# A change to a kernel

A Trainium2 kernel in raw Bass. Each change is traced through the code before it is run; then its result is given, and at the end why.

## The inputs

From the reference program:

~~~python
kernel_name = 'mk_seq_preln_d2_jaxref_r4_8c9ef9'
~~~

The reference program's inputs, by name, type and shape:

~~~text
L0_attn_x: float32 [1, 4096, 256]
L0_attn_Wq: float32 [256, 16, 16]
L0_attn_Wk: float32 [256, 16, 16]
L0_attn_Wv: float32 [256, 16, 16]
L0_attn_Wout: float32 [16, 16, 256]
L0_ffn_gate_w: float32 [8, 256]
L0_ffn_gate_b: float32 [8]
L0_ffn_expert_w: float32 [8, 256, 256]
L0_ffn_expert_b: float32 [8, 256]
L1_attn_Wq: float32 [256, 256]
L1_attn_bq: float32 [256]
L1_attn_Wk: float32 [256, 256]
L1_attn_bk: float32 [256]
L1_attn_Wv: float32 [256, 256]
L1_attn_bv: float32 [256]
L1_attn_Wo: float32 [256, 256]
L1_attn_bo: float32 [256]
L1_attn_temperature: float32 []
L1_attn_landmark_idx: int32 [64]
L1_ffn_weight: float32 [256, 256]
~~~

## The kernel

This version passes the check below. Parts that the changes do not touch are left out, as marked.

~~~python
from contextlib import ExitStack
import concourse.bass as bass
from concourse import mybir
F32 = mybir.dt.float32
BF16 = mybir.dt.bfloat16
I32 = mybir.dt.int32
ALU = mybir.AluOpType
ACT = mybir.ActivationFunctionType
AX = mybir.AxisListType.X
P = 128
N = 4096
D = 256
DC = D // P
H = 16
DH = D // H
T = 512
NT = N // T
SUB = T // P
G = 4
NG = H // G
E = 8
# ... lines 22 to 39 left out
        self.eng, self.sem, self.n = eng, sem, 0
# ... lines 41 to 50 left out
def ln_stats(dve, ch, x, st, mv, s_var):
    for s in range(SUB):
        ch.step(dve.bn_stats(st[:, s, :], x[:, s, :]))
    ch.wait()
    for s in range(SUB):
        dve.bn_aggr(mv[:, s, :], st[:, s, :]).then_inc(s_var, 1)
# ... lines 57 to 65 left out
def transpose_tile(pe, ps, bank, xn, ident, s_xn, n_xn, s_ps):
    for s in range(SUB):
        pe.wait_ge(s_xn, n_xn + s + 1)
        for c in range(DC):
            last = pe.transpose(ps[:, bank + c, s * P:(s + 1) * P], xn[:, s, c * P:(c + 1) * P], ident[:, :])
    last.then_inc(s_ps, 1)
def setup(nc, io, k, ps):
    names = ["w_in", "sgn_in", "gate_in", "small_in", "pool", "dve", "id_ok", "tr_ps", "tr_sb", "sgn"]
    with ExitStack() as ctx:
        sem = stage_sems(ctx, nc, "setup", names)
# ... lines 76 to 78 left out
        graw = ctx.enter_context(nc.sbuf_tensor("graw", [E, D], F32))
# ... lines 80 to 86 left out
        with nc.Block() as block:
            @block.sync
            def _(sp):
                for i, (name, _) in enumerate(weights):
# ... lines 91 to 99 left out
            def _(pool):
# ... lines 101 to 112 left out
                ch.link(pool.affine_select(out=k.identb[:, :], in_=z, pattern=[[-1, P]], compare_op=ALU.not_equal,
                                           fill=1.0, base=0, channel_multiplier=1))
                ch.link(pool.affine_select(out=k.mask_kq[:, :], in_=z, pattern=[[1, P]], compare_op=ALU.is_ge,
                                           fill=MASKED, base=0, channel_multiplier=-1))
                ch.link(pool.affine_select(out=k.mask_qk[:, :], in_=z, pattern=[[-1, P]], compare_op=ALU.is_ge,
                                           fill=MASKED, base=0, channel_multiplier=1))
                for tile, pat, rows in ((k.sel, [[-DH, 32]], 64), (k.blk2, [[-DH, G], [0, M]], 64),
# ... lines 120 to 124 left out
                ch.link(pool.affine_select(out=k.blk1[64:96], in_=k.blk1[64:96], pattern=[[-1, G], [0, M]],
# ... lines 126 to 144 left out
            def _(pe):
                pe.wait_ge(sem["id_ok"], 1)
                pe.wait_ge(sem["w_in"], 80)
                for i in range(5):
# ... lines 149 to 153 left out
                    for oc in range(DC):
                        for ic in range(DC):
                            last = pe.transpose(ps[:, 2 * (i % 2) + ic, oc * P:(oc + 1) * P],
                                                src[:, oc, ic * P:(ic + 1) * P], k.ident[:, :])
                    last.then_inc(sem["tr_ps"], 1)
                pe.wait_ge(sem["gate_in"], 16)
                for ic in range(DC):
                    last = pe.transpose(ps[:, 4, ic * E:(ic + 1) * E], graw[:, ic * P:(ic + 1) * P],
                                        k.ident[0:E, 0:E])
                last.then_inc(sem["tr_ps"], 1)
            @block.vector
            def _(dve):
# ... lines 166 to 171 left out
                for i, (_, dst) in enumerate(weights):
# ... lines 173 to 189 left out
def project(nc, io, k, ps, scr):
    names = ["x_in", "w_in", "dve", "pool", "var", "rstd", "xn", "xt_ps", "xt", "qk_ps", "v_ps", "p1", "rest", "p2", "p3",
             "v", "out", "one"]
    with ExitStack() as ctx:
        sb = lambda n, shape, dt=F32: ctx.enter_context(nc.sbuf_tensor(n, shape, dt))
        wsem = stage_sems(ctx, nc, "projw", ["in_", "ones"])
        sem = loop_sems(k.loop_sems, names)
# ... lines 197 to 199 left out
        st = sb("st_a", [P, SUB, 6])
        mv = sb("mv_a", [P, SUB, 2])
        rstd = sb("rstd_a", [P, SUB])
        xt = sb("xt_a", [P, DC, T])
        part = sb("part", [P, 2, 3, DC, T], BF16)
        rest = sb("rest", [P, 4, T])
        v = sb("v_a", [P, SUB, H, 2 * DH])
        with nc.Block() as block:
            @block.sync
            def _(sp):
                for i, name in enumerate(("L0_attn_Wq", "L0_attn_Wk", "L0_attn_Wv")):
                    sp.dma_start(w[:, i], io[name].rearrange("(c p) h e -> p c (h e)", p=P)).then_inc(wsem["in_"], 16)
                sp.wait_ge(wsem["in_"], 48)
            @block.gpsimd
            def _(pool):
                pool.memset(v[:, :, :, DH:2 * DH], 1.0).then_inc(wsem["ones"], 1)
                pool.wait_ge(wsem["ones"], 1)
        with nc.Fori(0, NT) as i:
            with nc.Block() as block:
                @block.sync
                def _(sp):
                    sp.dma_start(x[:], io["L0_attn_x"].rearrange("o (i s p) d -> (o i) p s d", s=SUB, p=P)[i]).then_inc(sem["x_in"], 16)
                    for a, dst in ((0, scr.q), (1, scr.k)):
                        sp.wait_ge(sem["p3"], 2 * (a + 1))
                        sp.wait_ge(sem["p2"], 2 * (a + 1))
                        sp.wait_ge(sem["p1"], 2 * (a + 1))
                        for n in range(3):
                            sp.dma_start(dst.rearrange("a (c p) (i n) -> i a p c n", c=DC, n=T)[i, n],
                                         part[:, a, n]).then_inc(sem["out"], 16)
                    sp.wait_ge(sem["v"], 1)
                    sp.dma_start(scr.v.rearrange("(i s p) n -> i p s n", s=SUB, p=P)[i],
                                 v[:].rearrange("p s h e -> p s (h e)")).then_inc(sem["out"], 16)
                    sp.wait_ge(sem["out"], 16 * 7)
                @block.vector
                def _(dve):
                    ch = Chain(dve, sem["dve"])
                    dve.wait_ge(sem["x_in"], 16)
                    ln_stats(dve, ch, x, st, mv, sem["var"])
                    ln_apply(dve, x, xn, mv, rstd, sem["rstd"], 1, sem["xn"])
                    for o in range(4):
                        a, c = o // DC, o % DC
                        dve.wait_ge(sem["p1"], o + 1)
                        dve.scalar_tensor_tensor(out=rest[:, o, :], in0=ps[:, 2 + o, :], scalar=(DH ** -0.5, 1.0)[a],
                                                 in1=part[:, a, 0, c, :], op0=ALU.mult, op1=ALU.subtract).then_inc(sem["rest"], 1)
                @block.gpsimd
                def _(pool):
                    ch = Chain(pool, sem["pool"])
                    ln_rstd(pool, ch, mv, rstd, k.neghalf, sem["var"], SUB, sem["rstd"])
                    for o in range(4):
                        a, c = o // DC, o % DC
                        pool.wait_ge(sem["rest"], o + 1)
                        pool.tensor_copy(part[:, a, 1, c, :], rest[:, o, :]).then_inc(sem["p2"], 1)
                        pool.wait_ge(sem["p2"], o + 1)
                        pool.tensor_tensor(part[:, a, 2, c, :], rest[:, o, :], part[:, a, 1, c, :],
                                           ALU.subtract).then_inc(sem["p3"], 1)
                @block.tensor
                def _(pe):
                    transpose_tile(pe, ps, 0, xn, k.ident, sem["xn"], 0, sem["xt_ps"])
                    pe.wait_ge(sem["xt"], 1)
                    for o in range(4):
                        a, c = o // DC, o % DC
                        for ic in range(DC):
                            mm = pe.matmul(ps[:, 2 + o, :], w[:, a, ic, c * P:(c + 1) * P], xt[:, ic, :],
                                           start=(ic == 0), stop=(ic == DC - 1))
                        mm.then_inc(sem["qk_ps"], 1)
                    for s in range(SUB):
                        for ic in range(DC):
                            mm = pe.matmul(ps[:, 6 + s // 2, (s % 2) * D:(s % 2 + 1) * D], xt[:, ic, s * P:(s + 1) * P],
                                           w[:, 2, ic, :], start=(ic == 0), stop=(ic == DC - 1))
                    mm.then_inc(sem["v_ps"], 1)
                @block.scalar
                def _(act):
                    act.wait_ge(sem["xt_ps"], 1)
                    act.activation(xt[:, :, :], ps[:, 0:DC, :], ACT.Copy).then_inc(sem["xt"], 1)
                    for o in range(4):
                        a, c = o // DC, o % DC
                        act.wait_ge(sem["qk_ps"], o + 1)
                        act.activation(part[:, a, 0, c, :], ps[:, 2 + o, :], ACT.Copy,
                                       scale=(DH ** -0.5, 1.0)[a]).then_inc(sem["p1"], 1)
                    act.wait_ge(sem["v_ps"], 1)
                    act.activation(v[:, :, :, 0:DH],
                                   ps[:, 6:8, :].rearrange("p b (s h e) -> p (b s) h e", s=2, e=DH), ACT.Copy).then_inc(sem["v"], 1)
            nc.all_engine_barrier(sems_to_clear=cleared(sem))
TILES = [1, 3, 5, 7, 6, 4, 2, 0]
QSLOTS = 4
KROWS = 6 * DH
SROWS = KROWS + 2
QPARTS = (0, 0, 1, 1, 0, 2)
# ... lines 288 to 334 stand in the diff
        return max(0, c - SUB * TILES[n]) * P
    names = [f"k_in{i}" for i in range(NT)] + [f"v_in{i}" for i in range(NT)] + [f"q_in{n}" for n in range(NTL)] + \
            [f"rows_in{n}" for n in range(NTL)] + [f"stored{n}" for n in range(NTL)] + \
            ["scores", "probs", "summed", "max_ps", "max_used", "neg_max", "turned", "out_sb", "dve"]
    with ExitStack() as ctx:
        sb = lambda n, shape, dt=F32: ctx.enter_context(nc.sbuf_tensor(n, shape, dt))
        wsem = stage_sems(ctx, nc, "attnw", ["ones"])
        sem = loop_sems(k.loop_sems, names)
        k_in, v_in = [sem[f"k_in{i}"] for i in range(NT)], [sem[f"v_in{i}"] for i in range(NT)]
        q_in, rows_in, stored = ([sem[f"{x}{n}"] for n in range(NTL)] for x in ("q_in", "rows_in", "stored"))
        kb = sb("kb", [P, G, N], BF16)
        qb = sb("qb", [P, QSLOTS, G, T], BF16)
        vb = sb("vb", [P, N // P, G * 2 * DH])
        pb = sb("pb", [P, 4, 2, T])
        mx = sb("mx", [P, 2, G, SUB, NT])
        nm = sb("nm", [P, G, SUB])
        cb = sb("cb", [P, 2, SUB, G, 2], BF16)
        cr = sb("cr", [2 * G, 2, T], BF16)
        ob = sb("ob", [P, QSLOTS, T])
        AV, RING = 4, 5
        with nc.Block() as block:
            @block.vector
            def _(dve):
                dve.memset(kb[KROWS:SROWS, :, :], 1.0).then_inc(wsem["ones"], 1)
                dve.wait_ge(wsem["ones"], 1)
        with nc.Fori(0, NG) as g:
            with nc.Block() as block:
                @block.sync
                def _(sp):
                    qv = scr.q.rearrange("a (g j d) n -> a g d j n", g=NG, j=G)
                    kv = scr.k.rearrange("a (g j d) n -> a g d j n", g=NG, j=G)
                    vv = scr.v.rearrange("(c p) (g m) -> g p c m", p=P, g=NG)
                    ov = scr.o.rearrange("(g r) n -> g r n", g=NG)
                    def load_q(n):
                        if n >= QSLOTS:
                            sp.wait_ge(sem["scores"], 2 * (last_chunk[n - QSLOTS] + 1))
                        for r, a in enumerate(QPARTS):
                            sp.dma_start(qb[r * DH:(r + 1) * DH, n % QSLOTS],
                                         qv[a, g][:, :, TILES[n] * T:(TILES[n] + 1) * T]).then_inc(q_in[n], 16)
                    def load_k(i):
                        for r, a in enumerate(KPARTS):
                            sp.dma_start(kb[r * DH:(r + 1) * DH, :, i * T:(i + 1) * T],
                                         kv[a, g][:, :, i * T:(i + 1) * T]).then_inc(k_in[i], 16)
                    def load_v(i):
                        sp.dma_start(vb[:, i * SUB:(i + 1) * SUB], vv[g][:, i * SUB:(i + 1) * SUB]).then_inc(v_in[i], 16)
                    def store(n):
                        sp.wait_ge(sem["out_sb"], n + 1)
                        sp.dma_start(ov[g][:, TILES[n] * T:(TILES[n] + 1) * T], ob[:, n % QSLOTS]).then_inc(stored[n], 16)
                    def send_rows(n):
                        sp.wait_ge(sem["turned"], n + 1)
                        for j in range(G):
                            sp.dma_start(qb[KROWS:SROWS, n % QSLOTS, j], cr[2 * j:2 * j + 2, n % 2]).then_inc(rows_in[n], 16)
                    load_q(0)
                    load_k(0)
                    load_k(1)
                    load_q(1)
                    load_v(0)
                    load_v(1)
                    for i in range(2, NT):
                        load_k(i)
                        load_v(i)
                        if i % 2 == 1 and (i + 1) // 2 < QSLOTS:
                            load_q((i + 1) // 2)
                    send_rows(0)
                    for n in range(NTL):
                        if n + 1 < NTL:
                            send_rows(n + 1)
                        if n + QSLOTS < NTL:
                            load_q(n + QSLOTS)
                        store(n)
                    for n in range(NTL):
                        sp.wait_ge(stored[n], 16)
                @block.tensor
                def _(pe):
                    def ring_bank(u):
                        i = ring_no[u]
                        if i >= MAXSLOTS:
                            pe.wait_ge(sem["max_used"], i - MAXSLOTS + 1)
                        return RING + i % MAXSLOTS
                    seen_k = seen_v = 0
                    for st in steps:
# ... lines 416 to 436 stand in the diff
                            for s in range(SUB):
                                mm = pe.matmul(ps[0:2 * G, bank, s * P:(s + 1) * P], cb[:, n % 2, s, :, :].rearrange("p j a -> p (j a)"),
# ... lines 439 to 463 stand in the diff
                            o = off(n, c)
                            while seen_v <= c // SUB:
                                pe.wait_ge(v_in[seen_v], 16)
                                seen_v += 1
                            if c == 0 and n > 0:
                                pe.wait_ge(sem["out_sb"], n)
                            pe.wait_ge(sem["probs"], 2 * q + 2)
                            for j in range(G):
                                mm = pe.matmul(ps[32 * j:32 * j + 32, AV, o:T], vb[:, c, 32 * j:32 * j + 32],
                                               pb[:, 2 * (q % 2) + j // 2, j % 2, o:T],
                                               start=(c == 0), stop=(q == last_chunk[n]), tile_position=(0, 32 * j),
                                               skip_group_check=True)
                            mm.then_inc(sem["summed"], 1)
                @block.scalar
                def _(act):
                    def copy_out(n):
                        act.wait_ge(sem["summed"], last_chunk[n] + 1)
                        if n >= QSLOTS:
                            act.wait_ge(stored[n - QSLOTS], 16)
                        act.activation(ob[:, n % QSLOTS], ps[:, AV, :], ACT.Copy).then_inc(sem["out_sb"], 1)
                    for q, (n, c) in enumerate(chunks):
                        o = off(n, c)
                        for pair in range(2):
                            u = 2 * q + pair
                            act.wait_ge(sem["scores"], u + 1)
                            if q >= 2 and pair == 0:
                                act.wait_ge(sem["summed"], q - 1)
                            act.activation(pb[:, 2 * (q % 2) + pair, :, o:T], ps[:, 2 * pair:2 * pair + 2, o:T],
                                           ACT.Exp).then_inc(sem["probs"], 1)
                        if c == 1 and n > 0:
                            copy_out(n - 1)
                    copy_out(NTL - 1)
                @block.vector
                def _(dve):
                    ch = Chain(dve, sem["dve"])
                    for i, u in enumerate(ring):
                        n = u[1]
                        t = TILES[n]
                        dve.wait_ge(sem["max_ps"], i + 1)
                        bank = RING + i % MAXSLOTS
                        if u[0] == "m":
                            s, b, j = u[2:]
                            width = T if b < t else (s + 1) * P
                            dve.tensor_reduce(mx[:, n % 2, j, s, b:b + 1], ps[:, bank, 0:width], AX, ALU.max)\
                               .then_inc(sem["max_used"], 1)
                            if (s, b, j) == (SUB - 1, t, G - 1):
                                dve.wait_ge(sem["max_used"], i + 1)
                                if n >= 2:
                                    dve.wait_ge(sem["turned"], n - 1)
                                ch.link(dve.tensor_reduce(nm[:, :, :], mx[:, n % 2, :, :, 0:t + 1], AX, ALU.max))
                                nms = nm[:, :, :].rearrange("p j s -> p s j")
                                ch.link(dve.tensor_scalar(cb[:, n % 2, :, :, 0], nms, -1.0, None, ALU.mult))
                                dve.scalar_tensor_tensor(out=cb[:, n % 2, :, :, 1], in0=nms, scalar=-1.0, in1=cb[:, n % 2, :, :, 0],
                                                         op0=ALU.mult, op1=ALU.subtract).then_inc(sem["neg_max"], 1)
                                dve.wait_ge(sem["neg_max"], n + 1)
                        else:
                            if n >= 2:
                                dve.wait_ge(rows_in[n - 2], 16 * G)
                            dve.tensor_copy(cr[:, n % 2, :], ps[0:2 * G, bank, :]).then_inc(sem["turned"], 1)
                            dve.wait_ge(sem["turned"], n + 1)
                            dve.engine_nop().then_inc(sem["max_used"], 1)
            nc.all_engine_barrier(sems_to_clear=cleared(sem))
def mix(nc, io, k, ps, scr):
    XP, TP, GP, EP, LP = 0, 2, 4, 5, 7
    names = ["x_in", "o_in", "den_in", "dve", "pool", "on", "o_ps", "var", "rstd", "xn", "xt_ps", "xt", "gl_ps", "expo",
             "expd", "gate", "gt_ps", "gt", "bias_ps", "e_ps", "e_used", "hot", "l_ps", "xcopy"]
    with ExitStack() as ctx:
        sb = lambda n, shape, dt=F32: ctx.enter_context(nc.sbuf_tensor(n, shape, dt))
        wsem = stage_sems(ctx, nc, "mixw", ["in_", "zero", "lrow", "lt_ps", "lt"])
        sem = loop_sems(k.loop_sems, names)
        wout, we, eb = sb("w_out", [P, DC, D]), sb("w_e", [P, DC, E, D]), sb("e_bias", [E, D])
        o, den = sb("o_c", [P, DC, T]), sb("den_c", [P, DC, T])
        x, x1 = sb("x_c", [P, SUB, D]), sb("x1_c", [P, SUB, D])
        xn, xt = sb("xn_c", [P, SUB, D]), sb("xt_c", [P, DC, T])
        st, mv, rstd = sb("st_c", [P, SUB, 6]), sb("mv_c", [P, SUB, 2]), sb("rstd_c", [P, SUB])
        lg, gm, gs = sb("lg", [P, SUB, E]), sb("gm", [P, SUB]), sb("gs", [P, SUB])
        more, ties = sb("more", [P, SUB, E, E]), sb("ties", [P, SUB, E, E])
        rank, ex, gate = sb("rank", [P, SUB, E]), sb("ex", [P, SUB, E]), sb("gate", [P, SUB, E])
        gt = sb("gt", [E, T])
        hot, tok = sb("hot", [P, SUB, M]), k.tok
        lx = sb("lx", [M, D])
        with nc.Block() as block:
            @block.sync
            def _(sp):
                sp.dma_start(wout[:], io["L0_attn_Wout"].rearrange("(c h) e n -> (h e) c n", c=DC)).then_inc(wsem["in_"], 16)
                for e in range(E):
                    sp.dma_start(we[:, :, e], io["L0_ffn_expert_w"][e].rearrange("(c p) n -> p c n", p=P)).then_inc(wsem["in_"], 16)
                sp.dma_start(eb[:], io["L0_ffn_expert_b"]).then_inc(wsem["in_"], 16)
                sp.wait_ge(wsem["in_"], 16 * (E + 2))
            @block.vector
            def _(dve):
                dve.memset(hot[:], 0.0).then_inc(wsem["zero"], 1)
            @block.tensor
            def _(pe):
                pe.wait_ge(wsem["zero"], 1)
                pe.matmul(ps[0:M, LP, 0:D], hot[:, 0, :], hot[:].rearrange("p s m -> p (s m)"), start=True, stop=True).then_inc(wsem["lrow"], 1)
                pe.wait_ge(wsem["lrow"], 1)
        with nc.Fori(0, NT) as i:
            with nc.Block() as block:
                @block.sync
                def _(sp):
                    ov = scr.o.rearrange("(c h two e) (i n) -> i two c h e n", c=DC, two=2, e=DH, n=T)
                    for c in range(DC):
                        sp.dma_start(den[:, c], ov[i, 1, c]).then_inc(sem["den_in"], 16)
                        sp.dma_start(o[:, c], ov[i, 0, c]).then_inc(sem["o_in"], 16)
                    sp.dma_start(x[:], io["L0_attn_x"].rearrange("o (i s p) d -> (o i) p s d", s=SUB, p=P)[i]).then_inc(sem["x_in"], 16)
                @block.tensor
                def _(pe):
                    pe.wait_ge(sem["on"], 1)
                    for s in range(SUB):
                        for c in range(DC):
                            mm = pe.matmul(ps[:, XP + s // 2, (s % 2) * D:(s % 2 + 1) * D], o[:, c, s * P:(s + 1) * P],
                                           wout[:, c, :], start=(c == 0), stop=(c == DC - 1))
                        mm.then_inc(sem["o_ps"], 1)
                    transpose_tile(pe, ps, TP, xn, k.ident, sem["xn"], 0, sem["xt_ps"])
# ... lines 579 to 611 left out
                def _(dve):
# ... lines 613 to 622 left out
                    ln_stats(dve, ch, x1, st, mv, sem["var"])
# ... lines 624 to 656 left out
                    ln_stats(dve, ch, x1, st, mv, sem["var"])
# ... lines 658 to 660 left out
                    dve.tensor_scalar(tok[:], tok[:], float(T), None, ALU.add).then_inc(sem["hot"], 1)
# ... lines 662 to 670 left out
                def _(act):
# ... lines 672 to 678 left out
                    act.activation(k.xn3t[:, :, bass.ds(i * T, T)], ps[:, TP:TP + DC, :], ACT.Copy).then_inc(sem["xt"], 1)
# ... lines 680 to 694 left out
def landmark_operands(nc, io, k, ps, la, lk, scr):
    with ExitStack() as ctx:
        sb = lambda n, shape, dt=F32: ctx.enter_context(nc.sbuf_tensor(n, shape, dt))
        sem = stage_sems(ctx, nc, "lm", ["dve", "act", "l_ps", "lk", "sq", "n_ps", "ready", "w_ps", "w", "out"])
        sq, sql = sb("sq_la", [64, G, G * M]), sb("sq_lk", [64, G, M])
        wm = sb("wm", [M, H, M])
        laf = la[:].rearrange("p g j m -> p g (j m)")
        with nc.Block() as block:
            @block.tensor
            def _(pe):
# ... lines 705 to 710 left out
                pe.matmul(ps[NROW:NROW + 32, 1, 0:G * M], k.sel[:, :], sql[:].rearrange("p g m -> p (g m)"), start=True, stop=True,
# ... lines 712 to 716 left out
                pe.wait_ge(sem["ready"], 1)
                for g in range(G):
# ... lines 719 to 722 left out
            def _(dve):
                ch = Chain(dve, sem["dve"])
                ch.step(dve.memset(lk[OROW:LROWS], 1.0))
                for g in range(G):
                    ch.step(dve.tensor_copy(la[NROW:NROW + 32, g], k.blk1[NROW:NROW + 32]))
                dve.wait_ge(sem["l_ps"], 1)
                for g in range(G):
# ... lines 730 to 732 left out
                for g in range(G):
                    ch.step(dve.tensor_tensor(la[0:64, g], bc(lk[0:64, g, :], 1, [64, G, M]), k.blk2[:], ALU.mult))
# ... lines 735 to 738 left out
                ch.step(dve.tensor_copy(lk[NROW:NROW + 32], ps[NROW:NROW + 32, 1, 0:G * M].rearrange("p (g m) -> p g m", g=G)))
                ch.link(dve.tensor_copy(laf[OROW:LROWS].rearrange("p (b g) m -> p b (g m)", b=2), ps[OROW:LROWS, 2:4, :]))
                dve.engine_nop().then_inc(sem["ready"], 1)
# ... lines 742 to 754 left out
def invert(nc, io, k, ps, scr, winv):
    with ExitStack() as ctx:
        sb = lambda n, shape, dt=F32: ctx.enter_context(nc.sbuf_tensor(n, shape, dt))
        wsem = stage_sems(ctx, nc, "invw", ["in_", "zero", "done", "out", "back"])
        sem = stage_sems(ctx, nc, "inv", ["dve", "piv", "swept"])
# ... lines 760 to 772 left out
        with nc.Block() as block:
# ... lines 774 to 780 left out
            def _(dve):
# ... lines 782 to 796 left out
                dve.engine_nop().then_inc(wsem["done"], 1)
            @block.sync
            def _(sp):
                sp.wait_ge(wsem["done"], 1)
# ... lines 801 to 806 left out
def rows_of(k, i):
    return k.xn3t[:, :, bass.ds(i * T, T)]
def operand_pe(pe, k, ps, w, xt, sq, sem, NB):
# ... lines 810 to 814 left out
    for g in range(G):
        mm = pe.matmul(ps[32 * g:32 * g + 32, NB, :], k.sel[:, :], sq[:, g, :], start=True, stop=True,
                       tile_position=(0, 32 * g), skip_group_check=True)
# ... lines 818 to 836 left out
def keys(nc, io, k, ps, a, xt, sq, zt, acc):
    with ExitStack() as ctx:
        sb = lambda n, shape, dt=F32: ctx.enter_context(nc.sbuf_tensor(n, shape, dt))
        wsem = stage_sems(ctx, nc, "keysw", ["zero", "z_ps"])
        sem = loop_sems(k.loop_sems, OPERAND + ["xt_in", "v_ps", "v", "c_ps", "clamp", "phi", "z_ps", "acc"])
        v = sb("v_e", [P, SUB, D])
        cl, phi = sb("cl_e", [P, 2, H * M]), sb("phi_e", [P, 2, H * M])
        with nc.Block() as block:
# ... lines 845 to 849 left out
            def _(pe):
                pe.wait_ge(wsem["zero"], 2)
                for b in range(2):
                    mm = pe.matmul(ps[:, 6 + b, :], acc[:, 0:P], acc[:, 0:T], start=True, stop=True)
                mm.then_inc(wsem["z_ps"], 1)
                pe.wait_ge(wsem["z_ps"], 1)
        with nc.Fori(0, NT) as i:
            with nc.Block() as block:
# ... lines 858 to 861 left out
                def _(pe):
# ... lines 863 to 873 left out
                    for s in range(SUB + 1):
                        if s < SUB:
                            if s >= 2:
                                pe.wait_ge(sem["clamp"], s - 1)
                            for g in range(G):
# ... lines 879 to 882 left out
                        if s > 0:
# ... lines 884 to 886 left out
                            for b in range(2):
                                mm = pe.matmul(ps[:, 6 + b, :], v[:, s - 1, b * P:(b + 1) * P], phi[:, (s - 1) % 2, b * T:(b + 1) * T],
# ... lines 889 to 922 left out
        sem = stage_sems(ctx, nc, "solve", ["zt", "s_ps", "z_ps", "z", "y_ps", "y"])
# ... lines 924 to 955 left out
def landmarks(nc, io, k, ps, scr):
    with ExitStack() as ctx:
        sb = lambda n, shape, dt=F32: ctx.enter_context(nc.sbuf_tensor(n, shape, dt))
        winv = sb("winv", [P, PAIRS, P])
        with ExitStack() as inner:
            lk = inner.enter_context(nc.sbuf_tensor("lk", [P, G, M], F32))
            landmark_operands(nc, io, k, ps, k.la, lk, scr)
            invert(nc, io, k, ps, scr, winv)
        a, xt, sq = sb("a_keys", [P, G, T]), sb("xt_keys", [P, DC, T]), sb("sq_keys", [64, G, T])
        zt, acc = sb("zt", [P, DC, T]), sb("acc", [P, H * M])
        keys(nc, io, k, ps, a, xt, sq, zt, acc)
        solve(nc, io, k, ps, winv, zt, acc)
def queries(nc, io, k, ps, out):
    with ExitStack() as ctx:
        sb = lambda n, shape, dt=F32: ctx.enter_context(nc.sbuf_tensor(n, shape, dt))
        wsem = stage_sems(ctx, nc, "qryw", ["one"])
        sem = loop_sems(k.loop_sems, OPERAND + ["xt_in", "c_ps", "clamp", "phi", "n_ps", "on", "dve", "pool", "xb", "o_ps", "var",
                                             "rstd", "xn", "xt_ps", "xt", "f_ps", "res", "out"])
        a, xt, sq = sb("a_q", [P, G, T]), sb("xt_q", [P, DC, T]), sb("sq_q", [64, G, T])
        cl, phi = sb("cl_q", [P, 2, T]), sb("phi_q", [P, PAIRS, T])
        nr, ot = sb("nr_q", [P, DC, T]), sb("ot_q", [P, DC, T])
        xb, x3, xn, x4 = (sb(f"{n}_q", [P, SUB, D]) for n in ("xb", "x3", "xn", "x4"))
        st, mv, rstd = sb("st_q", [P, SUB, 6]), sb("mv_q", [P, SUB, 2]), sb("rstd_q", [P, SUB])
        xt4 = sb("xt4_q", [P, DC, T])
# ... lines 980 to 984 left out
        with nc.Fori(0, NT) as i:
            with nc.Block() as block:
# ... lines 987 to 1024 left out
                def _(dve):
# ... lines 1026 to 1042 left out
                    ln_stats(dve, ch, x3, st, mv, sem["var"])
# ... lines 1044 to 1063 left out
def build(nc, io, out, stages=("project", "attend", "mix", "landmarks", "queries")):
    scr = Names()
    scr.q = nc.dram_tensor("q_parts", (3, D, N), BF16, kind="Internal").ap()
    scr.k = nc.dram_tensor("k_parts", (3, D, N), BF16, kind="Internal").ap()
    scr.v = nc.dram_tensor("v_ones", (N, H * 2 * DH), F32, kind="Internal").ap()
    scr.o = nc.dram_tensor("attn_sums", (H * 2 * DH, N), F32, kind="Internal").ap()
    scr.w = nc.dram_tensor("kernel_matrix", (H, M, M), F32, kind="Internal").ap()
    scr.wi = nc.dram_tensor("kernel_inverse", (H, M, M), F32, kind="Internal").ap()
    with ExitStack() as ctx:
        sb = lambda n, shape, dt=F32: ctx.enter_context(nc.sbuf_tensor(n, shape, dt))
        ps = ctx.enter_context(nc.psum_tensor("ps", [P, 8, T], F32))
# ... lines 1075 to 1083 left out
        k.ident, k.identb = sb("ident", [P, P]), sb("identb", [P, P], BF16)
        k.mask_kq, k.mask_qk = sb("mask_kq", [P, P], BF16), sb("mask_qk", [P, P], BF16)
# ... lines 1086 to 1089 left out
        k.blk2 = sb("blk2", [64, G, M])
        k.blk1 = sb("blk1", [P, G, M])
        k.headmask = sb("headmask", [P, 8, M])
        k.regi = sb("regi", [M, M])
        k.before = sb("before", [P, E, E])
# ... lines 1095 to 1107 left out
        if "landmarks" in stages:
            k.la, k.y = sb("la", [P, G, G, M]), sb("y", [P, PAIRS, 2, 32])
# ... lines 1110 to 1116 left out
def kernel(**inputs):
# ... lines 1118 to 1123 left out
    for name in _INS:
# ... lines 1125 to 1128 left out
        io[name] = nc.dram_tensor(f"in_{name}", a.shape, _mybir.dt.from_np(a.dtype), kind="ExternalInput").ap()
    out = nc.dram_tensor("out_x", (1, N, D), F32, kind="ExternalOutput").ap()
# ... lines 1131 to 1133 left out
~~~

## The check

Each version is built for the chip and then run in the instruction-level simulator with its race detector on. The run must end, and the outputs must be finite and agree with the reference within bounds. A version can fail by a data race, a semaphore race, a deadlock, NaN or inf, wrong values, a read of memory that it has not written, or a refusal by the build. The simulator fills memory that was never written with NaN and refuses most reads of bytes that still belong to an earlier tile. The race detector takes semaphore waits and drains, with what follows from them, as order. Queue order serves between TensorE's matmuls and transposes, except in the row-tile case below; on another engine it does not order a compute instruction's write after an earlier compute instruction's read, whatever the distance. It also counts as data races, when nothing orders them, two engines on one PSUM bank and 32-partition quadrant, reads included; two matmuls from different row tiles of one tiling mode into one bank and quadrant; and two Pool instructions in which different Q7 cores both read or both write the same 16 partitions, the cores being counted from each operand's start partition. A wait on an engine's compute instruction covers its earlier compute instructions. Most reads of SBUF or PSUM bytes last written under another tensor's name are refused, padding included.

## Change 1, to the kernel above

~~~diff
--- before.py
+++ after.py
@@ -288,47 +288,80 @@
 KPARTS = (0, 1, 0, 1, 2, 0)
 MAXSLOTS = 3
 def attend_schedule():
-    max_steps = [[("m", n, s, b) for s in range(SUB) for b in range(t + 1)] for n, t in enumerate(TILES)]
-    flat = [(n, st) for n, steps in enumerate(max_steps) for st in steps]
-    out, at, turned = [], 0, 0
-    def advance(k, upto):
-        nonlocal at
-        while k > 0 and at < len(flat) and flat[at][0] <= upto:
-            out.append(flat[at][1])
-            at += 1
-            k -= 1
-    def done(n):
-        return at >= sum(len(s) for s in max_steps[:n + 1])
+    HOP, ROWS_IN, LOAD, COPY = 0.15, 2.5, 2.5, 0.6
+    never = 1e9
     chunks = [(n, c) for n, t in enumerate(TILES) for c in range(SUB * (t + 1))]
-    advance(len(flat), 0)
-    pending = None
-    for i, (n, c) in enumerate(chunks):
-        if c == 0:
-            advance(len(flat), n)
-            while turned <= n:
-                out.append(("t", turned))
-                turned += 1
-        out.append(("s", n, c))
-        if pending:
-            out.append(("a", *pending))
-        pending = (n, c)
-        advance(1, n + QSLOTS - 1)
-        if turned < len(TILES) and turned == n + 1 and done(turned) and c == SUB * (TILES[n] + 1) - 3:
-            out.append(("t", turned))
-            turned += 1
-    out.append(("a", *pending))
-    return out
+    last = [chunks.index((n, SUB * (t + 1) - 1)) for n, t in enumerate(TILES)]
+    maxima = [(n, s, b, j) for n, t in enumerate(TILES) for s in range(SUB) for b in range(t + 1) for j in range(G)]
+    order = []
+    pe = act = dve = copied = 0.0
+    exp_end, scores_end, summed, ring_end, max_end, rows = [], [], [], [], {}, {}
+    at = {"a": 0, "t": 0, "s": 0, "m": 0}
+    def width(n, c):
+        return T - P * max(0, c - SUB * TILES[n])
+    def ring_free():
+        return ring_end[-MAXSLOTS] + HOP if len(ring_end) >= MAXSLOTS else 0.0
+    while at["s"] < 2 * len(chunks) or at["a"] < len(chunks):
+        ready = {}
+        if at["a"] < len(chunks) and at["s"] >= 2 * at["a"] + 2:
+            ready["a"] = exp_end[2 * at["a"] + 1] + HOP
+            if chunks[at["a"]][1] == 0:
+                ready["a"] = max(ready["a"], copied + HOP)
+        if at["t"] in max_end:
+            ready["t"] = max(max_end[at["t"]] + HOP, ring_free())
+        if at["s"] < 2 * len(chunks):
+            q = at["s"] // 2
+            n, c = chunks[q]
+            if at["a"] >= q - 1 and (c > 0 or n in rows):
+                ready["s"] = max(rows[n], exp_end[at["s"] - 2] + HOP if at["s"] >= 2 else 0.0)
+        if at["m"] < len(maxima):
+            n = maxima[at["m"]][0]
+            load = scores_end[2 * last[n - QSLOTS] + 1] + LOAD if n >= QSLOTS and len(scores_end) > 2 * last[n - QSLOTS] + 1 else \
+                never if n >= QSLOTS else 0.0
+            if load < never:
+                ready["m"] = max(load, ring_free())
+        kind = min(ready, key=lambda x: (max(pe, ready[x]), "atsm".index(x)))
+        start = max(pe, ready[kind])
+        i = at[kind]
+        at[kind] += 1
+        if kind == "a":
+            n, c = chunks[i]
+            pe = start + width(n, c) * 4 / 2400
+            summed.append(pe)
+            if i == last[n]:
+                act = copied = max(act, pe + HOP) + COPY
+            order.append(("a", n, c))
+        elif kind == "t":
+            pe = start + 0.24
+            dve = max(dve, pe + HOP) + 0.62
+            ring_end.append(dve)
+            rows[i] = dve + ROWS_IN
+            order.append(("t", i))
+        elif kind == "s":
+            q = i // 2
+            n, c = chunks[q]
+            pe = start + 2 * width(n, c) / 2400 + (0.11 if c >= SUB * TILES[n] else 0.0)
+            scores_end.append(pe)
+            act = max(act, pe + HOP, summed[q - 2] + HOP if q >= 2 else 0.0) + 2 * width(n, c) / 1200 + 0.1
+            exp_end.append(act)
+            order.append(("s", n, c, i % 2))
+        else:
+            n, s, b, j = maxima[i]
+            w = T if b < TILES[n] else (s + 1) * P
+            pe = start + w / 2400 + (0.06 if b == TILES[n] else 0.0)
+            dve = max(dve, pe + HOP) + w / 960 + 0.08
+            ring_end.append(dve)
+            if (s, b, j) == (SUB - 1, TILES[n], G - 1):
+                dve += 0.45
+                max_end[n] = dve
+            order.append(("m", n, s, b, j))
+    return order
 def attend(nc, io, k, ps, scr):
     steps = attend_schedule()
     chunks = [(n, c) for n, t in enumerate(TILES) for c in range(SUB * (t + 1))]
     chunk_no = {nc_: i for i, nc_ in enumerate(chunks)}
     last_chunk = [chunk_no[(n, SUB * (t + 1) - 1)] for n, t in enumerate(TILES)]
-    ring = []
-    for st in steps:
-        if st[0] == "m":
-            ring += [(*st, j) for j in range(G)]
-        elif st[0] == "t":
-            ring.append(st)
+    ring = [st for st in steps if st[0] in "mt"]
     ring_no = {u: i for i, u in enumerate(ring)}
     NTL = len(TILES)
     def off(n, c):
@@ -416,21 +449,20 @@
                         n = st[1]
                         t = TILES[n]
                         if st[0] == "m":
-                            s, b = st[2], st[3]
-                            if s == 0 and b == 0:
+                            s, b, j = st[2:]
+                            if (s, b, j) == (0, 0, 0):
                                 pe.wait_ge(q_in[n], 16 * len(QPARTS))
                             while seen_k <= b:
                                 pe.wait_ge(k_in[seen_k], 16 * len(KPARTS))
                                 seen_k += 1
                             width = T if b < t else (s + 1) * P
-                            for j in range(G):
-                                bank = ring_bank((*st, j))
-                                mm = pe.matmul(ps[:, bank, 0:width], qb[0:KROWS, n % QSLOTS, j, s * P:(s + 1) * P],
-                                               kb[0:KROWS, j, b * T:b * T + width], start=True, stop=(b < t))
-                                if b == t:
-                                    mm = pe.matmul(ps[:, bank, s * P:width], k.identb[:, :], k.mask_qk[:, :],
-                                                   start=False, stop=True)
-                                mm.then_inc(sem["max_ps"], 1)
+                            bank = ring_bank(st)
+                            mm = pe.matmul(ps[:, bank, 0:width], qb[0:KROWS, n % QSLOTS, j, s * P:(s + 1) * P],
+                                           kb[0:KROWS, j, b * T:b * T + width], start=True, stop=(b < t))
+                            if b == t:
+                                mm = pe.matmul(ps[:, bank, s * P:width], k.identb[:, :], k.mask_qk[:, :],
+                                               start=False, stop=True)
+                            mm.then_inc(sem["max_ps"], 1)
                         elif st[0] == "t":
                             pe.wait_ge(sem["neg_max"], n + 1)
                             bank = ring_bank(st)
@@ -439,25 +471,21 @@
                                                k.identb[:, :], start=True, stop=True)
                             mm.then_inc(sem["max_ps"], 1)
                         elif st[0] == "s":
-                            c = st[2]
-                            q = chunk_no[(n, c)]
+                            c, pair = st[2:]
+                            u = 2 * chunk_no[(n, c)] + pair
                             o = off(n, c)
-                            if c == 0:
+                            if c == 0 and pair == 0:
                                 pe.wait_ge(rows_in[n], 16 * G)
+                            if u >= 2:
+                                pe.wait_ge(sem["probs"], u - 1)
                             diagonal = c >= SUB * t
-                            for pair in range(2):
-                                u = 2 * q + pair
-                                if u >= 2:
-                                    pe.wait_ge(sem["probs"], u - 1)
-                                for hh in range(2):
-                                    j = 2 * pair + hh
-                                    bank = 2 * pair + hh
-                                    mm = pe.matmul(ps[:, bank, o:T], kb[0:SROWS, j, c * P:(c + 1) * P],
-                                                   qb[0:SROWS, n % QSLOTS, j, o:T], start=True, stop=not diagonal)
-                                    if diagonal:
-                                        mm = pe.matmul(ps[:, bank, o:o + P], k.identb[:, :], k.mask_kq[:, :],
-                                                       start=False, stop=True)
-                                mm.then_inc(sem["scores"], 1)
+                            for j in (2 * pair, 2 * pair + 1):
+                                mm = pe.matmul(ps[:, j, o:T], kb[0:SROWS, j, c * P:(c + 1) * P],
+                                               qb[0:SROWS, n % QSLOTS, j, o:T], start=True, stop=not diagonal)
+                                if diagonal:
+                                    mm = pe.matmul(ps[:, j, o:o + P], k.identb[:, :], k.mask_kq[:, :],
+                                                   start=False, stop=True)
+                            mm.then_inc(sem["scores"], 1)
                         else:
                             c = st[2]
                             q = chunk_no[(n, c)]
~~~

### Trace

1. The diff, in its order.
 - `attend_schedule` is rewritten. A list scheduler with a timing model (`HOP`, `LOAD`, `COPY`) now emits `("s", n, c, pair)`, `("m", n, s, b, j)`, `("t", n)` and `("a", n, c)`.
 - `ring` becomes a filter of the steps; it touches `ring_no`, PSUM banks 5 to 7 and `max_ps`/`max_used`.
 - The PE "m" branch does one `j` per step; it touches `qb`, `kb` and `k.identb`.
 - The PE "s" branch does one pair per step; it touches PSUM banks 0 to 3, `probs`, `scores` and `rows_in`.
 - The "a" branch, and the Activation, Vector and SP blocks, are untouched.

2. Ring numbering. `ring = [st for st in steps if st[0] in "mt"]` gives 5-tuples for "m" and 2-tuples for "t". Vector reads `n = u[1]` and `s, b, j = u[2:]`, which fits. PE calls `ring_bank(st)` with the same tuple, so bank `5 + i % 3` agrees on both sides. `max_ps` rises once per entry on PE. On Vector `max_used` rises once per entry, through the reduce or the `engine_nop`. For i = 3 PE waits for `max_used` 1, which frees bank 5. The counts are consistent.

3. The "m" branch. For tile 0 (t = 1), trips run s = 0..3, b = 0..1, j = 0..3, 32 entries. `q_in` is waited at (0, 0, 0), the tile's first entry, since `maxima` is emitted in list order. The last, (3, 1, 3), has width 512 and a mask over columns 384..511. Operands are those of the removed inner loop. No fault here.

4. Could Vector and the ring wait on themselves? At a tile's last maximum with n >= 2 Vector waits `turned` n-1, which it raises itself at "t" n-2. The scheduler makes "t" ready at `max_end + HOP`, and ties favour "t" over "m". Tile n-1 alone has at least 16 maxima after that point, and 64 or more for the early ones, so "t" n-2 precedes the last maximum of tile n. That suspicion closes.

5. The "s" branch. For pair 0 of the first chunk `rows_in[n]` is waited. For u = 2 PE waits `probs` 1, which says banks 0 and 1 have been read by exp 0; for u = 3, `probs` 2 covers banks 2 and 3. `scores` rises once per pair, so after step u it holds u+1, the value Activation awaits. The last is u = 287 (144 chunks). Data ordering matches the removed code.

6. The order of "a" against "s". In the removed schedule, each chunk's whole "s" was appended before the pending "a", so `a(n, 0)` came after both pairs of `s(n, 1)`. Does the new schedule keep that? The code that depends on it is on Activation:
 `if c == 1 and n > 0: copy_out(n - 1)`
 It stands after the `for pair in range(2)` loop. So `out_sb` reaches n only after both exps of chunk (n, 1), each behind `act.wait_ge(sem["scores"], u + 1)`. On PE, `a(n, 0)` begins with `if c == 0 and n > 0: pe.wait_ge(sem["out_sb"], n)`. Hence both pairs of `s(n, 1)` must precede `a(n, 0)` on PE.

7. What the scheduler knows of this. On the last "a" of a tile it sets `act = copied = max(act, pe + HOP) + COPY`, modelling the copy as issued right behind that sum, not after chunk (n, 1). For `a(n, 0)` it requires only `at["s"] >= 2 * at["a"] + 2`, its own chunk's pairs, and a ready time of at least `copied + HOP`.

8. Tile 1, by index. Tile 0 has t = 1 and chunks q = 0..7. Tile 1 starts at q = 8, with (1, 1) at q = 9. The relevant ready times:
 - a 7 (last sum of tile 0): `exp_end[15] + HOP`; its c is 7, so no `copied` term applies.
 - s 17 (second pair of q = 8): `max(rows[1], exp_end[15] + HOP)`, never earlier than a 7.
 Ties go by `"atsm".index`, "a" first, so a 7 is emitted before s 17. Therefore `copied` is folded into `act` before s 17's exp is added, and `exp_end[17]` exceeds `copied`.

9. Next, a 8, which is `a(1, 0)`. Its ready time is `max(exp_end[17] + HOP, copied + HOP)` = `exp_end[17] + HOP`. Step s 19, the second pair of (1, 1), has ready `max(rows[1], exp_end[17] + HOP)`, which is equal or later. Could PE being late reverse this? The key is `max(pe, ready[x])`, the same `pe` for both, so the outcome is at worst a tie, and "a" wins it. Could s 19 have been emitted before a 8 became eligible? Eligibility needs `at["s"] >= 18`, reached on emitting s 17; s 18 and s 19 come later. So a 8 precedes s 19 whatever the modelled durations.

10. Run that on the engines. PE reaches `a(1, 0)` and waits `out_sb` >= 1. Activation has finished the exps of q = 8. For q = 9 pair 0 it waits `summed` 8, which a 7 supplies, and `scores` 19 if s 18 was issued. For pair 1 it waits `scores` >= 20. The 20th increment belongs to s 19, behind the blocked "a" on PE. If s 18 was not issued, it stops one pair earlier. `copy_out(0)` is behind that wait, and it alone (for n = 1) raises `out_sb` to 1. The final `copy_out(NTL - 1)` is later still. The Trainium skill's account of these engines as independent instruction streams that meet only through semaphores offers no way out: each waits for the other's later instruction.

11. Remaining places. SP's `store(0)` also waits `out_sb` 1, and `load_q(5)` stands behind it, so SP stops too. Nothing outside PE and Activation can raise `out_sb` or `scores`. Does anything fail before tile 1's first sum? Tile 0 has n = 0, so its first sum has no `out_sb` wait, and step 5's waits guard its banks. `pb` reuse is guarded by the `summed` wait at q >= 2. No earlier race appears in the changed lines.

12. Weighing. The circular wait follows from the tie rule and equal ready times, so it is fixed in the instruction order of the first group, tile 1. The forecast is a hang: PE on `out_sb` 1, Activation on `scores`.

Verdict before the run: it deadlocks (chance of passing: 3 in 100).

### Result

The version deadlocked.

~~~text
DeadlockException: Deadlock detected!
simulate(): machine quiescent with 19 timeline(s) still parked — deadlock:
  core 0 I-1191: parked on SemWait { wait: SyncWait { sync_type: semaphore, id: 147, ant_name: Some("loop_47"), wait_mode: sem_ge_imm, wait_value: Some(1), wait_reg: None }, receive_overhead_ns: 12 }
  core 0 I-3930: parked on SemWait { wait: SyncWait { sync_type: semaphore, id: 140, ant_name: Some("loop_40"), wait_mode: sem_ge_imm, wait_value: Some(20), wait_reg: None }, receive_overhead_ns: 8 }
  core 0 I-4866: parked on SemWait { wait: SyncWait { sync_type: semaphore, id: 143, ant_name: Some("loop_43"), wait_mode: sem_ge_imm, wait_value: Some(113), wait_reg: None }, receive_overhead_ns: 7 }
[cut]
~~~

## Trying a fix

Step 10 found it: `loop_40` is `scores`, awaited at 20 by Activation; `loop_47` is `out_sb`, awaited at 1, by SP or PE, which the cut message does not tell. `loop_43`, `max_ps` at 113, is Vector starved behind PE. The copy must need only scores issued before `a(n, 0)`.

~~~diff
--- before.py
+++ after.py
@@ -519,5 +519,5 @@
                             act.activation(pb[:, 2 * (q % 2) + pair, :, o:T], ps[:, 2 * pair:2 * pair + 2, o:T],
                                            ACT.Exp).then_inc(sem["probs"], 1)
-                        if c == 1 and n > 0:
+                        if c == 0 and n > 0:
                             copy_out(n - 1)
                     copy_out(NTL - 1)
~~~

`copy_out(n - 1)` now follows only the exps of chunk (n, 0). The scheduler puts both its score pairs, and the last sum of tile n-1, before `a(n, 0)`, so `out_sb` can rise. Bank 4 keeps its waits. The remaining risk is SP's chain of `send_rows`, `load_q` and `store` against Vector's unmodelled `rows_in` wait; maxima of tile n+1 come after all scores of tile n-3, which appears to break every cycle there. Chance of passing: 92 in 100.

The patched version passed the check.

The run confirms the reading and the place of the copy; it ran in the simulator, not on a chip. The patch cures the fault: it changes an instruction order and adds no wait. All of change 1 stays. It gives up the copy's place after the exps of (n, 1), which now queue behind it. The copy still follows the second exp of (n, 0), where the scheduler's model can put it earlier. The other side of the cycle could be mended instead: the scheduler could hold `a(n, 0)`, for n > 0, until both pairs of `s(n, 1)` are emitted (not run).

## Why change 1 failed

The rule that decides the case is in the code: two queues must not each wait for the other's later instruction. In the first kernel the same Activation lines were safe, because `pending` emitted each sum only after the whole next chunk's scores. By the Trainium skill's overview, engines have separate streams that meet only through semaphores, so a chip would hang too (not run).

The trace in hindsight. The forecast was right. Steps 6 to 10 decided it: step 6 found the copy behind both exps of (n, 1), and step 9 showed by the tie rule that `a(1, 0)` precedes `s 19`. Step 10 left open whether `s 18` was issued before the blocked sum; the parked value 20, not 19, shows that it was. Step 11's stop of SP at `store(0)` fits the wait for `out_sb` 1, though the message does not name the engine. Step 4's closing on `turned` rests partly on modelled times; the patched version passes with the same schedule. No second fault showed.

To carry over. When a change reorders one engine's instruction list, check every other engine whose program order was fixed by hand against the old order, here where `copy_out` sits among the exps, and follow the waits for a cycle, which may stand at any tile boundary and may run over more than two engines.
